# Rescheduling the second layer norm, the FFN weight preparation and the first FC1 start in the hand-synchronised ViT tower kernel

A Trainium2 kernel in raw Bass, reviewed for correctness before it was run.

## The reference

~~~python
import numpy as np
import jax
import jax.numpy as jnp
def _softmax(x, axis=-1):
    return jax.nn.softmax(x, axis=axis)
def _gelu(x):
    return jax.nn.gelu(x, approximate=True)
def _silu(x):
    return jax.nn.silu(x)
def _sigmoid(x):
    return jax.nn.sigmoid(x)
def _layernorm(x, axis=-1, eps=1e-05):
    m = jnp.mean(x, axis=axis, keepdims=True)
    v = jnp.var(x, axis=axis, keepdims=True)
    return (x - m) / jnp.sqrt(v + eps)
def _scatter_add(tgt, idx, src, axis=0):
    return tgt.at[idx].add(src)
def _segment_sum(src, seg, n):
    return jax.ops.segment_sum(src, seg, n)
kernel_name = 'mk_vit_tower_d1_tok_img1024_r4_d0eb12'
def setup_inputs(seed: int=0):
    np.random.seed(seed)
    _w = jnp.asarray
    def _rec_inputs():
        import jax
        import jax.numpy as jnp
        _rk = jax.random.key(seed)
        x = jax.random.uniform(jax.random.fold_in(_rk, 1), (8, 3, 256, 256), jnp.float32, 0.0, 1)
        return x
    x = _rec_inputs()
    def _L0_tok_setup():
        import jax, jax.numpy as jnp
        import numpy as np
        _GRAY_W = (0.2989, 0.587, 0.114)
        key = jax.random.key(seed)
        x = jax.random.uniform(key, (32, 3, 256, 256), dtype=jnp.float32)
        sx = jnp.array([[-3.0, 0.0, 3.0], [-10.0, 0.0, 10.0], [-3.0, 0.0, 3.0]], dtype=jnp.float32)
        scharr = jnp.stack([sx, sx.T])[:, None, :, :]
        return {'x': x, 'scharr': scharr}
    _L0_tok_all = _L0_tok_setup()
    _L0_tok_in = {k: v for k, v in _L0_tok_all.items() if k in ('scharr',)}
    del _L0_tok_all
    def _L0_attn_setup():
        import jax, jax.numpy as jnp
        import numpy as np
        import math
        EMBED = 256
        HEADS = 16
        HEAD_DIM = EMBED // HEADS
        B, N = (2, 512)
        key = jax.random.key(seed)
        ks = jax.random.split(key, 8)
        s = 1.0 / math.sqrt(EMBED)
        Wq = jax.random.uniform(ks[0], (EMBED, EMBED), jnp.float32, -s, s)
        bq = jax.random.uniform(ks[1], (EMBED,), jnp.float32, -s, s)
        Wk = jax.random.uniform(ks[2], (EMBED, EMBED), jnp.float32, -s, s)
        bk = jax.random.uniform(ks[3], (EMBED,), jnp.float32, -s, s)
        Wv = jax.random.uniform(ks[4], (EMBED, EMBED), jnp.float32, -s, s)
        bv = jax.random.uniform(ks[5], (EMBED,), jnp.float32, -s, s)
        Wp = jax.random.normal(ks[6], (HEAD_DIM, HEAD_DIM), jnp.float32)
        x = jax.random.normal(ks[7], (B, N, EMBED), jnp.float32)
        return {'x': x, 'Wq': Wq, 'bq': bq, 'Wk': Wk, 'bk': bk, 'Wv': Wv, 'bv': bv, 'Wp': Wp}
    _L0_attn_all = _L0_attn_setup()
    _L0_attn_in = {k: v for k, v in _L0_attn_all.items() if k in ('Wq', 'bq', 'Wk', 'bk', 'Wv', 'bv', 'Wp')}
    del _L0_attn_all
    def _L0_ffn_setup():
        import jax, jax.numpy as jnp
        import numpy as np
        B, S, H, F, G = (8, 512, 256, 1024, 128)
        EPS = 1e-05
        def _dequant(q, scales, g):
            K, N = q.shape
            w = (q.astype(jnp.float32) - 128.0).reshape(K // g, g, N) * scales[:, None, :]
            return w.reshape(K, N)
        key = jax.random.key(seed)
        ks = jax.random.split(key, 8)
        x = jax.random.normal(ks[0], (B, S, H), dtype=jnp.float32)
        ln_gamma = jnp.ones((H,), jnp.float32)
        ln_beta = jnp.zeros((H,), jnp.float32)
        fc1_q = jax.random.randint(ks[1], (H, F), 0, 64, dtype=jnp.int32)
        fc2_q = jax.random.randint(ks[2], (F, H), 0, 64, dtype=jnp.int32)
        fc1_scales = jax.random.uniform(ks[3], (H // G, F), jnp.float32) * 0.02 + 0.001
        fc2_scales = jax.random.uniform(ks[4], (F // G, H), jnp.float32) * 0.02 + 0.001
        fc1_bias = jax.random.normal(ks[5], (F,), jnp.float32) * 0.02
        fc2_bias = jax.random.normal(ks[6], (H,), jnp.float32) * 0.02
        return {'x': x, 'ln_gamma': ln_gamma, 'ln_beta': ln_beta, 'fc1_q': fc1_q, 'fc1_scales': fc1_scales, 'fc1_bias': fc1_bias, 'fc2_q': fc2_q, 'fc2_scales': fc2_scales, 'fc2_bias': fc2_bias}
    _L0_ffn_all = _L0_ffn_setup()
    _L0_ffn_in = {k: v for k, v in _L0_ffn_all.items() if k in ('ln_gamma', 'ln_beta', 'fc1_q', 'fc1_scales', 'fc1_bias', 'fc2_q', 'fc2_scales', 'fc2_bias')}
    del _L0_ffn_all
    return {'x': x, 'L0_tok_scharr': _L0_tok_in['scharr'], 'L0_attn_Wq': _L0_attn_in['Wq'], 'L0_attn_bq': _L0_attn_in['bq'], 'L0_attn_Wk': _L0_attn_in['Wk'], 'L0_attn_bk': _L0_attn_in['bk'], 'L0_attn_Wv': _L0_attn_in['Wv'], 'L0_attn_bv': _L0_attn_in['bv'], 'L0_attn_Wp': _L0_attn_in['Wp'], 'L0_ffn_ln_gamma': _L0_ffn_in['ln_gamma'], 'L0_ffn_ln_beta': _L0_ffn_in['ln_beta'], 'L0_ffn_fc1_q': _L0_ffn_in['fc1_q'], 'L0_ffn_fc1_scales': _L0_ffn_in['fc1_scales'], 'L0_ffn_fc1_bias': _L0_ffn_in['fc1_bias'], 'L0_ffn_fc2_q': _L0_ffn_in['fc2_q'], 'L0_ffn_fc2_scales': _L0_ffn_in['fc2_scales'], 'L0_ffn_fc2_bias': _L0_ffn_in['fc2_bias']}
def reference(x, L0_tok_scharr, L0_attn_Wq, L0_attn_bq, L0_attn_Wk, L0_attn_bk, L0_attn_Wv, L0_attn_bv, L0_attn_Wp, L0_ffn_ln_gamma, L0_ffn_ln_beta, L0_ffn_fc1_q, L0_ffn_fc1_scales, L0_ffn_fc1_bias, L0_ffn_fc2_q, L0_ffn_fc2_scales, L0_ffn_fc2_bias):
    import jax
    import jax.numpy as jnp
    def _L0_tok_ref(x, scharr):
        import jax, jax.numpy as jnp
        import numpy as np
        _GRAY_W = (0.2989, 0.587, 0.114)
        w = jnp.asarray(_GRAY_W, dtype=x.dtype)
        gray = jnp.einsum('bchw,c->bhw', x, w)[:, None]
        edges = jax.lax.conv_general_dilated(gray, scharr, window_strides=(1, 1), padding='SAME', dimension_numbers=('NCHW', 'OIHW', 'NCHW'))
        abs_edges = jnp.sqrt(jnp.square(edges))
        edge = abs_edges.sum(axis=1) / 2
        return edge
    def _L0_attn_ref(x, Wq, bq, Wk, bk, Wv, bv, Wp):
        import jax, jax.numpy as jnp
        import numpy as np
        import math
        EMBED = 256
        HEADS = 16
        HEAD_DIM = EMBED // HEADS
        B, N = (2, 512)
        Bb, Nn, E = x.shape
        H, D = (HEADS, HEAD_DIM)
        q = (x @ Wq + bq).reshape(Bb, Nn, H, D)
        k = (x @ Wk + bk).reshape(Bb, Nn, H, D)
        v = (x @ Wv + bv).reshape(Bb, Nn, H, D)
        q = jnp.einsum('bnhe,ei->bnhi', q, Wp)
        k = jnp.einsum('bnhe,ei->bnhi', k, Wp)
        scores = jnp.einsum('bnhi,bmhi->bnhm', q, k) / math.sqrt(D)
        attn = jax.nn.softmax(scores, axis=-1)
        out = jnp.einsum('bnhm,bmhe->bnhe', attn, v).reshape(Bb, Nn, E)
        return out
    def _L0_ffn_ref(x, ln_gamma, ln_beta, fc1_q, fc1_scales, fc1_bias, fc2_q, fc2_scales, fc2_bias):
        import jax, jax.numpy as jnp
        import numpy as np
        B, S, H, F, G = (8, 512, 256, 1024, 128)
        EPS = 1e-05
        def _dequant(q, scales, g):
            K, N = q.shape
            w = (q.astype(jnp.float32) - 128.0).reshape(K // g, g, N) * scales[:, None, :]
            return w.reshape(K, N)
        residual = x
        mu = jnp.mean(x, axis=-1, keepdims=True)
        var = jnp.mean(jnp.square(x - mu), axis=-1, keepdims=True)
        h = (x - mu) * jax.lax.rsqrt(var + EPS) * ln_gamma + ln_beta
        hf = h.reshape(-1, H)
        w1 = _dequant(fc1_q, fc1_scales, G)
        y = hf @ w1 + fc1_bias
        y = jax.nn.silu(y)
        w2 = _dequant(fc2_q, fc2_scales, G)
        z = y @ w2 + fc2_bias
        return residual + 0.5 * z.reshape(residual.shape)
    h = _L0_tok_ref(x, L0_tok_scharr)
    h = h + _L0_attn_ref(_layernorm(h, axis=-1), L0_attn_Wq, L0_attn_bq, L0_attn_Wk, L0_attn_bk, L0_attn_Wv, L0_attn_bv, L0_attn_Wp)
    h = h + _L0_ffn_ref(_layernorm(h, axis=-1), L0_ffn_ln_gamma, L0_ffn_ln_beta, L0_ffn_fc1_q, L0_ffn_fc1_scales, L0_ffn_fc1_bias, L0_ffn_fc2_q, L0_ffn_fc2_scales, L0_ffn_fc2_bias)
    return h
_drawn_inputs = setup_inputs
def setup_inputs(seed=0):
    import zlib
    import numpy as np
    out = dict(_drawn_inputs(seed))
    spreads = {'L0_ffn_ln_gamma': (1.0, 0.2), 'L0_ffn_ln_beta': (0.0, 0.1)}
    factors = {}
    for name, (base, spread) in spreads.items():
        noise = np.random.default_rng([zlib.crc32(name.encode()), seed]).standard_normal(out[name].shape)
        drawn = base * np.exp(spread * noise) if base else spread * noise
        out[name] = jnp.asarray(drawn.astype(out[name].dtype))
    for name, factor in factors.items():
        out[name] = (out[name] * factor).astype(out[name].dtype)
    return out
~~~

## The kernel before

This version passed the check below.

Parts that the change does not touch are left out, as marked.

~~~python
import concourse.bass as bass
from concourse import mybir
from contextlib import ExitStack
def vit_tower_kernel(nc, x, scharr, Wq, bq, Wk, bk, Wv, bv, Wp, ln_gamma, ln_beta,
                     fc1_q, fc1_scales, fc1_bias, fc2_q, fc2_scales, fc2_bias, out):
    fp32 = mybir.dt.float32
    fp32r = mybir.dt.float32r
    i32 = mybir.dt.int32
    ALU = mybir.AluOpType
    ACT = mybir.ActivationFunctionType
    AX = mybir.AxisListType
    P = 128
    B, C, N, E = x.shape
    NT = N // P
    KE = E // P
    D = Wp.shape[0]
    HEADS = E // D
    HPT = P // D
    F = fc1_q.shape[1]
    FT = F // P
    PAIRS = B // 2
    COLS = 2 * N
    EPS = 1e-5
    GRAY = (0.2989, 0.587, 0.114)
    Q_SCALE = float(D) ** -0.5
    SPLIT = 3 * D
    HALF = P // 2
    KSTACK = SPLIT + 2
    UNITS = HEADS // 2
    VW = D + 1
    OROWS = 32
    SLOTS = B * UNITS
    AHEAD = 12
    GROUPS = B * 4
    XBUF = 4
    PBUF = 11
    OBUF = 6
    KB = 1024
# ... lines 39 to 117 left out
    ntf = at("ntf", 115, [P, KE, COLS], fp32)
    n3 = [at(f"n3{p}", 123 + 4 * p, [P, NT, 2, E], fp32) for p in range(PAIRS)]
    nt_h = at("nt_h", 99, [P, 2, KE, COLS], fp32r)
    nt_l = at("nt_l", 107, [P, 2, KE, COLS], fp32r)
# ... lines 122 to 125 left out
    qk_dram = nc.dram_tensor("qk_parts", [PAIRS, 2, 2, E, COLS], fp32).ap()
    def otr_of(G):
        r = G % OBUF
        return otr_a[:, r] if r < 4 else otr_b[:, r - 4]
    ctx = ExitStack()
    with ctx:
        def sem(name):
            return ctx.enter_context(nc.semaphore(name))
        bank = [ctx.enter_context(nc.psum_tensor(f"bank{r}", [P, COLS], fp32)) for r in range(8)]
# ... lines 135 to 191 left out
        s_bn = sem("statistics2")
        s_mv2 = sem("moments2")
        s_n3 = sem("n3_ready")
        s_nt = sem("nt_ready")
        s_res = sem("residual_ready")
        s_f1 = sem("fc1_done")
# ... lines 198 to 202 left out
        QKV = [(0, 0), (1, 0), (0, 1), (1, 1), None, None]
        turns = []
        for p in range(-1, PAIRS):
            if p + 1 < PAIRS:
                turns.extend(("tok", p + 1, i) for i in range(2 if p >= 0 else 4))
            if p >= 0:
                turns.extend(("xt", p, kf) for kf in range(KE))
# ... lines 210 to 223 left out
        def wait_read(eng, key):
            n = turn[key]
            eng.wait_ge(s_free[n % 4], n // 4 + 1)
        def filled(key):
            return s_fill[turn[key] % 4]
        def freed(key):
            return s_free[turn[key] % 4]
        Q1_AT_V = {0: 0, 2: 1, 4: 2}
        def neg_after(s):
            b, i = s // UNITS, s % UNITS
            if i in (1, 5) and b + 1 < B:
                return (b + 1, i // 4)
        def out_after(s):
            b, i = s // UNITS - 1, s % UNITS
            if i in (4, 5) and b >= 0:
                return (b, i - 4)
        END = SLOTS + 6
        LATE = SLOTS - AHEAD
        N3_AT = {LATE: (0, 0), LATE + 1: (0, 1)}
        F1_AT = {SLOTS - 6 + i: (i // KE, i % KE) for i in range(6)}
        entries = []
        def head_entries(k):
            entries.extend(("head", k, v) for v in range(2))
        for k in range(6):
            head_entries(k)
        entries.append(("neg", 0, 0))
        for k in range(6, 8):
            head_entries(k)
        entries.append(("neg", 0, 1))
        for k in range(8, AHEAD):
            head_entries(k)
        for s in range(END):
            if s + AHEAD < SLOTS:
                head_entries(s + AHEAD)
            if neg_after(s):
                entries.append(("neg",) + neg_after(s))
            if out_after(s):
                entries.append(("out",) + out_after(s))
            if s in N3_AT:
                entries.append(("n3",) + N3_AT[s])
        for p in range(1, PAIRS):
            entries.extend(("n3", p, kf) for kf in range(KE))
        entry = {key: n for n, key in enumerate(entries)}
        assert len(entry) == len(entries)
        ebank, before, held = {}, {}, {}
        wide = max(n for n, key in enumerate(entries) if key[0] == "head") + 1
        for n, key in enumerate(entries):
            if n < wide:
                r = n % 4
            else:
                r = 1 if key == ("n3", 0, 1) else 0
            ebank[key], before[key] = r, held.get(r, -1)
            held[r] = n
        in_b = [max(n for n, key in enumerate(entries) if ebank[key] == r and not (key[0] == "n3" and key[1] >= 1)) for r in range(4)]
        def entry_bank(key):
            return bank[ebank[key]]
        def wait_entry(eng, key):
            eng.wait_ge(s_ent, entry[key] + 1)
        def wait_room(eng, key):
            if before[key] >= 0:
                eng.wait_ge(s_done, before[key] + 1)
        LN_AT = (23, 39, 55)
        NORM_AT = (28, 48, 60)
        F1_BANKS = (2, 3, 1)
        N3_MADE = {FT * (p - 1) + kf: (p, kf) for p in range(1, PAIRS) for kf in range(KE)}
        N3_READ = {n + 2: key for n, key in N3_MADE.items()}
        block = ctx.enter_context(nc.Block())
        @block.sync
        def _(eng):
            def load_x(b):
                if b >= XBUF:
                    eng.wait_ge(s_gray, b - XBUF + 1)
                eng.dma_start(xr[:, b % XBUF], x[b].rearrange("c (t p) w -> p c t w", p=P)).then_inc(s_x[b % XBUF], 16)
            def store_qk(p, i):
                op, m = QKV[i]
                wait_read(eng, ("qkv", p, i))
                for part, src in enumerate((qk_h, qk_l)):
                    eng.dma_start(qk_dram[p, op, part, m * P:(m + 1) * P, :], src[:, i, :].bitcast(fp32)).then_inc(s_store[i], 16)
            def load_qk(p, m, k):
                r = p % 2
                op, slot, v = k // 6, k // 2 % 3, k % 2
# ... lines 305 to 312 left out
            def pass_neg(b, half):
# ... lines 314 to 317 left out
                for v in range(2):
                    row = HALF * v + SPLIT
                    eng.dma_start(qs[row:row + 2, (b // 2) % 2, half * 4:(half + 1) * 4, cols].bitcast(fp32),
                                  negrow[8 * v:8 * v + 8, half, :].bitcast(fp32)).then_inc(s_nld[half], 16)
            def load_ffn(layer, part):
                q, sc, tiles = ((fc1_q, fc1_scales, KE), (fc2_q, fc2_scales, FT))[layer]
                lo, hi = (part % 2) * tiles // 2, (part % 2 + 1) * tiles // 2
                n = KE * F // tiles
                if part < 2:
                    src = q.rearrange("(k p) n -> p k n", p=P)[:, lo:hi]
                    eng.dma_start(wraw[:, lo * n:hi * n].rearrange("p (k n) -> p k n", k=hi - lo), src).then_inc(s_wraw, 16)
                else:
                    src = sc[lo:hi].rearrange("(a g) n -> a (g n)", a=1).broadcast_to([P, (hi - lo) * n])
                    eng.dma_start(wscale[:, lo * n:hi * n], src).then_inc(s_wraw, 16)
# ... lines 332 to 380 left out
            for s in range(SLOTS):
                if s >= 1 and neg_after(s - 1):
                    pass_neg(*neg_after(s - 1))
                for p in (2, 3):
                    first = UNITS * (2 * p - 3) + 4
                    for m in range(KE):
                        k = s - first - 4 * m
                        if 0 <= k < 4:
                            if k == 0:
                                stored(p, m)
                            eng.wait_ge(s_p2, max(s, UNITS * (2 * p - 3) + 4 * (m + 1)))
                            for i in range(3 * k, 3 * k + 3):
                                load_qk(p, m, i)
                if s in (2, 3, 5, 6):
                    if s == 2:
                        wait_read(eng, ("qkv", PAIRS - 1, 5))
                        for i in range(4):
                            eng.wait_ge(s_store[i], 32 * PAIRS)
                    eng.wait_ge(s_p2, s)
                    load_ffn(0, (2, 3, 5, 6).index(s))
                if s in (24, 25, 26, 27):
                    if s == 24:
                        eng.wait_ge(s_w1f, 2)
                    eng.wait_ge(s_p2, s)
                    load_ffn(1, (24, 25, 26, 27).index(s))
            for p in range(PAIRS):
                for j in range(4):
                    h, b = j // 2, j % 2
                    eng.wait_ge(s_osb, 4 * p + j + 1)
                    eng.dma_start(out[2 * p + b, h * P:(h + 1) * P, :], osb[:, h, b * E:(b + 1) * E]).then_inc(s_out[h], 16)
            for r in range(2):
                eng.wait_ge(s_out[r], 32 * PAIRS)
        @block.gpsimd
        def _(eng):
            chain = [0]
            def link(ins):
                chain[0] += 1
                ins.then_inc(s_pl, 1)
                eng.wait_ge(s_pl, chain[0])
            eng.memset(ident[:], 0.0).then_inc(s_zero, 1)
            eng.memset(masks[:], 0.0).then_inc(s_zero, 1)
            eng.wait_ge(s_zero, 2)
            eng.memset(ones[:], 1.0).then_inc(s_zero, 1)
# ... lines 424 to 429 left out
            for c in range(C):
                for n, q in enumerate((0, 32, 64)):
# ... lines 432 to 434 left out
                    if c < C - 1:
                        link(ins)
                    else:
                        ins.then_inc(s_halom, 1)
                        eng.wait_ge(s_halom, n + 1)
            eng.wait_ge(s_scharr, 16)
            for dy in range(3):
                for dx in range(3):
                    w = s_all[:, 9 + 3 * dy + dx:9 + 3 * dy + dx + 1]
                    dst = bandp[:, dy - 1, dx] if dy else band1[:, dx]
                    ins = eng.tensor_scalar(dst, masks[:, dy], w, 0.5, ALU.mult, ALU.mult)
            link(ins)
            for i in range(2):
                link(eng.tensor_tensor(band1[:], band1[:], bandp[:, i], ALU.add))
            link(eng.tensor_scalar(band_h[:, 1], band1[:], 1.0, 0.0, ALU.mult, ALU.add))
            eng.tensor_tensor(band_l[:, 1], band1[:], band_h[:, 1].bitcast(fp32), ALU.subtract).then_inc(s_band1, 1)
            link(eng.memset(mhalf[:], -0.5))
            eng.memset(vals[:, :, :, 0:HEADS * VW].rearrange("p b t (h v) -> p (b t) h v", v=VW)[:, :, :, D:VW], 1.0).then_inc(s_zero, 1)
            eng.memset(vals[:].rearrange("p b t n -> p (b t) n")[:, :, HEADS * VW:], 0.0).then_inc(s_zero, 1)
# ... lines 454 to 466 left out
            def tok_rstd(p, t):
                js = slice(2 * t, 2 * t + 2)
                eng.wait_ge(s_mv, NT * p + t + 1)
                link(eng.tensor_scalar(vareps[:, js], mv[:, js, 1], EPS, 1.0, ALU.add, ALU.mult))
                eng.tensor_tensor(rstd[:, js], vareps[:, js], mhalf[:, js], ALU.pow).then_inc(s_rstd, 1)
            def split_max(b, half):
                u = 2 * b + half
                eng.wait_ge(s_done, entry[("head", UNITS * b + 4 * half + 3, 1)] + 1)
                if u >= 1:
                    wait_entry(eng, ("neg", (u - 1) // 2, (u - 1) % 2))
                src = negmax[:, b % 2, half * 4:(half + 1) * 4].rearrange("p u v t -> p v t u")
                hi, lo = ([negsplit[:, :, 8 * v + 4 * part:8 * v + 4 * part + 4] for v in range(2)] for part in range(2))
                for v in range(2):
                    ins = eng.tensor_scalar(hi[v].bitcast(fp32r), src[:, v], 1.0, 0.0, ALU.mult, ALU.add)
                link(ins)
                for v in range(2):
                    ins = eng.tensor_tensor(lo[v], src[:, v], hi[v], ALU.subtract)
                ins.then_inc(s_split, 1)
            def add_attention(b, t):
                u = NT * b + t
                eng.wait_ge(s_done, entry[("out", b, t)] + 1)
                h = hid[:, b // 2, t, b % 2, :]
                eng.tensor_tensor(h, h, att[:, u % 2, :], ALU.add).then_inc(s_h2, 1)
            def normalise(p):
                eng.wait_ge(s_mv2, p + 1)
                var = mv[:, :, 1]
                link(eng.tensor_scalar(vareps[:], var, EPS, 1.0, ALU.add, ALU.mult))
                link(eng.tensor_tensor(rstd[:], vareps[:], mhalf[:], ALU.pow))
                link(eng.tensor_tensor(share[:], rstd[:], rstd[:], ALU.mult))
                link(eng.tensor_tensor(share[:], share[:], var, ALU.mult))
                link(eng.tensor_scalar(share[:], share[:], EPS, 1.0, ALU.add, ALU.mult))
                link(eng.tensor_tensor(rstd2[:], share[:], mhalf[:], ALU.pow))
                eng.tensor_tensor(rboth[:], rstd[:], rstd2[:], ALU.mult)
                eng.tensor_scalar(rplus[:, p], rstd[:], 1.0, 1.0, ALU.add, ALU.mult)
                link(eng.tensor_scalar(nmean[:], mv[:, :, 0], -1.0, 0.0, ALU.mult, ALU.add))
                link(eng.tensor_tensor(nshift[:, p], nmean[:], rstd[:], ALU.mult))
                for j in range(4):
                    ins = eng.tensor_scalar(n3[p][:, j // 2, j % 2, :], hid[:, p, j // 2, j % 2, :], nmean[:, j:j + 1], rboth[:, j:j + 1],
                                            ALU.add, ALU.mult)
                ins.then_inc(s_n3, 1)
                eng.wait_ge(s_n3, p + 1)
            def residual(p, j):
                h = hid[:, p, j // 2, j % 2, :]
                link(eng.tensor_scalar(h, h, rplus[:, p, j:j + 1], nshift[:, p, j:j + 1], ALU.mult, ALU.add))
                eng.tensor_tensor(h, h, b2[:], ALU.add).then_inc(s_res, 1)
            def w1_step(i):
                k, i = i // 6, i % 6
                cols = slice(k * F, (k + 1) * F)
                full = w1full[:, cols]
                if i == 0:
                    eng.wait_ge(s_wraw, 16 * 4)
                    link(eng.tensor_scalar(full, wraw[:, cols], -128.0, 1.0, ALU.add, ALU.mult))
                elif i in (1, 2):
                    h = slice((i - 1) * F // 2, i * F // 2)
                    ins = eng.tensor_tensor(full[:, h], full[:, h], wscale[:, cols][:, h], ALU.mult)
                    if i == 1:
                        link(ins)
                    else:
                        ins.then_inc(s_w1f, 1)
                        eng.wait_ge(s_w1f, k + 1)
                elif i == 3:
                    link(eng.tensor_scalar(w1_h[:, k], full, 1.0, 0.0, ALU.mult, ALU.add))
                else:
                    h = slice((i - 4) * F // 2, (i - 3) * F // 2)
                    eng.tensor_tensor(w1_l[:, k, h], full[:, h], w1_h[:, k, h].bitcast(fp32), ALU.subtract).then_inc(s_w1r, 1)
            def w2_step(i):
                k, i = i // 6, i % 6
                cols = slice(k * F, (k + 1) * F)
                full = wraw[:, cols].bitcast(fp32)
                w2h, w2l = (w[:].rearrange("p f e -> p (f e)")[:, cols] for w in (w2_h, w2_l))
                if i == 0:
                    eng.wait_ge(s_wraw, 16 * 8)
                    link(eng.tensor_scalar(full, wraw[:, cols], -128.0, 0.5, ALU.add, ALU.mult))
                elif i in (1, 2):
                    h = slice((i - 1) * F // 2, i * F // 2)
                    link(eng.tensor_tensor(full[:, h], full[:, h], wscale[:, cols][:, h], ALU.mult))
                elif i == 3:
                    link(eng.tensor_scalar(w2h, full, 1.0, 0.0, ALU.mult, ALU.add))
                else:
                    h = slice((i - 4) * F // 2, (i - 3) * F // 2)
                    eng.tensor_tensor(w2l[:, h], full[:, h], w2h[:, h].bitcast(fp32), ALU.subtract).then_inc(s_w2r, 1)
            gray_low(2)
            gray_low(3)
            tok_rstd(0, 0)
            tok_rstd(0, 1)
            tok_rstd(1, 0)
            tok_rstd(1, 1)
            gray_low(4)
            gray_low(5)
            tok_rstd(2, 0)
            tok_rstd(2, 1)
            gray_low(6)
            gray_low(7)
            tok_rstd(3, 0)
            tok_rstd(3, 1)
            split_max(0, 0)
            split_max(0, 1)
            split_max(1, 0)
            w1_at = [s for s in range(8, 28) if s % 8 not in (3, 7)][:12]
            w2_at = [s for s in range(31, 50) if s % 8 not in (3, 7)][:12]
            for s in range(END):
                b = s // UNITS
                if s % UNITS == 7 and b + 2 < B:
                    split_max(b + 2, 0)
                if s % UNITS == 3 and b + 1 < B:
                    split_max(b + 1, 1)
                if out_after(s):
                    add_attention(*out_after(s))
                if s == 9:
                    eng.wait_ge(s_small, 16 * 4)
                    link(eng.tensor_scalar(b2[:], b2[:], 0.5, 0.0, ALU.mult, ALU.add))
                if s in w1_at:
                    w1_step(w1_at.index(s))
                if s in w2_at:
                    w2_step(w2_at.index(s))
                if s in NORM_AT:
                    normalise(NORM_AT.index(s))
            for p in range(PAIRS):
                if p == 2:
                    normalise(PAIRS - 1)
                for j in range(4):
                    residual(p, j)
        @block.vector
        def _(eng):
            chain = [0]
            def link(ins):
                chain[0] += 1
                ins.then_inc(s_dv, 1)
                eng.wait_ge(s_dv, chain[0])
            eng.memset(unused[:], 0.0).then_inc(s_cleared, 1)
            eng.memset(halo_x[:], 0.0).then_inc(s_cleared, 1)
            eng.memset(halo_b[:].bitcast(fp32), 0.0).then_inc(s_border, 1)
            for g in (gray_h, gray_l):
                for c in (0, E + 1):
                    eng.memset(g[:].rearrange("p a t b e -> p (a t b) e")[:, :, c:c + 1].bitcast(fp32), 0.0).then_inc(s_border, 1)
            eng.wait_ge(s_scharr, 16)
            eng.wait_ge(s_masks, 3)
            for dy in range(3):
                for dx in range(3):
                    w = s_all[:, 3 * dy + dx:3 * dy + dx + 1]
                    if dy == 0:
                        ins = eng.tensor_scalar(band[:, dx], masks[:, dy], w, None, ALU.mult)
                    else:
                        ins = eng.scalar_tensor_tensor(out=band[:, dx], in0=masks[:, dy], scalar=w,
                                                       in1=band[:, dx], op0=ALU.mult, op1=ALU.add)
                link(ins)
            link(eng.tensor_scalar(band_h[:, 0], band[:], 0.5, None, ALU.mult))
# ... lines 614 to 616 left out
            def gray_add(b):
                g = gray[:, b % 2]
                eng.wait_ge(s_gray0, b + 1)
                link(eng.scalar_tensor_tensor(out=g, in0=xr[:, b % XBUF, 1], scalar=GRAY[1], in1=g, op0=ALU.mult, op1=ALU.add))
                eng.scalar_tensor_tensor(out=g, in0=xr[:, b % XBUF, 2], scalar=GRAY[2], in1=g, op0=ALU.mult, op1=ALU.add).then_inc(s_gray, 1)
            def gray_low(b):
                p = b // 2
# ... lines 624 to 630 left out
            for t in range(NT):
                dy = 2 if t == 0 else 0
                ins = eng.tensor_tensor(halo_p[:, t], halo_m[:, t].unsqueeze(1).broadcast_to([P, 2, 3]),
                                        s_all[:].rearrange("p (k a) -> p k a", k=2)[:, :, 3 * dy:3 * dy + 3], ALU.mult)
            link(ins)
            link(eng.tensor_reduce(halo_w[:], halo_p[:].rearrange("p t k x -> p (t k) x"), AX.X, ALU.add))
            link(eng.tensor_scalar(halo_wh[:], halo_w[:], 0.5, None, ALU.mult))
            link(eng.scalar_tensor_tensor(out=halo_wl[:], in0=halo_w[:], scalar=0.5, in1=halo_wh[:].bitcast(fp32),
# ... lines 639 to 641 left out
            for t in range(NT):
                edge = P - 1 if t == 0 else 0
                ins = eng.tensor_copy(halo_b[:, t, :, edge], halo_wh[0:96, 2 * t:2 * t + 2].bitcast(fp32))
            link(ins)
            for t in range(NT):
                edge = P - 1 if t == 0 else 0
                ins = eng.tensor_copy(halo_b[32:64, t, :, edge], halo_wl[32:64, 2 * t:2 * t + 2])
            ins.then_inc(s_halo_b, 1)
# ... lines 650 to 660 left out
            def weights(op):
                scale = Q_SCALE if op == 0 else 1.0
                eng.wait_ge(s_fold, op + 1)
                folded = bank[2 + op][:, :].rearrange("p (k n) -> p k n", k=KE)
# ... lines 665 to 670 left out
            def edges(p, t):
                wait_read(eng, ("tok", p, 2 * t))
                wait_read(eng, ("tok", p, 2 * t + 1))
                h = hid[:, p, t].rearrange("p b e -> p (b e)")
                eng.tensor_tensor(h, h, absd[:, t], ALU.add).then_inc(s_edges, 1)
            def moments(src, st, m, done, js=range(4)):
                for j in js:
# ... lines 678 to 682 left out
            def tok_moments(p, t):
                eng.wait_ge(s_edges, NT * p + t + 1)
                moments(hid[:, p], stats, mv, s_mv, (2 * t, 2 * t + 1))
            def tok_normalise(p, t):
                eng.wait_ge(s_rstd, NT * p + t + 1)
                if p >= 1 and t == 0:
                    wait_filled(eng, ("xt", p - 1, KE - 1))
                for j in (2 * t, 2 * t + 1):
                    ins = eng.tensor_scalar(xn[:, j // 2, j % 2, :], hid[:, p, j // 2, j % 2, :], mv[:, j, 0:1], rstd[:, j:j + 1],
                                            ALU.subtract, ALU.mult)
                ins.then_inc(s_xn, 1)
# ... lines 694 to 697 left out
            def qkv_out(p, i):
                key = ("qkv", p, i)
                if QKV[i] is None:
                    b = 2 * p + i - 4
                    wait_filled(eng, key)
                    for t in range(NT):
                        dst = vals[:, b, t, 0:HEADS * VW].rearrange("p (h v) -> p h v", v=VW)[:, :, 0:D]
                        src = turn_bank(key)[:, t * E:(t + 1) * E].rearrange("p (h d) -> p h d", d=D)
                        ins = eng.tensor_tensor(dst, src, bv2[:, t].rearrange("p (h d) -> p h d", d=D), ALU.add)
                        if t == 0:
                            link(ins)
                    ins.then_inc(freed(key), 1)
                else:
                    op, m = QKV[i]
                    eng.wait_ge(s_hi, 6 * p + 2 + i + 1)
                    eng.scalar_tensor_tensor(out=qk_l[:, i], in0=turn_bank(key)[:, :], scalar=qk_bias[:, op, m:m + 1],
                                             in1=qk_h[:, i].bitcast(fp32), op0=ALU.add, op1=ALU.subtract).then_inc(freed(key), 1)
            def largest(k):
                b, u = k // UNITS, k % UNITS
# ... lines 717 to 729 left out
            def scale_out(b, t):
# ... lines 731 to 737 left out
                eng.tensor_tensor(att[:, u % 2, :].rearrange("p (h d) -> p h d", d=D), v[:, :, 0:D],
                                  recip[:, t].unsqueeze(2).broadcast_to([P, HEADS, D]), ALU.mult).then_inc(s_done, 1)
            def moments2(p, j):
                if j < 4:
                    eng.wait_ge(s_h2, 2 * NT * (p + 1))
                    eng.bn_stats(stats[:, j, :], hid[:, p, j // 2, j % 2, :]).then_inc(s_bn, 1)
                else:
                    eng.wait_ge(s_bn, 4 * (p + 1))
                    if p >= 1:
                        eng.wait_ge(s_n3, p)
                    for j in range(4):
                        ins = eng.bn_aggr(mv[:, j, :], stats[:, j, :])
                    ins.then_inc(s_mv2, 1)
            def nt_parts(p, kf):
                key = ("n3", p, kf)
                wait_entry(eng, key)
                if p == 0 and kf == 0:
# ... lines 755 to 760 left out
                if p >= 1:
                    eng.wait_ge(s_nt, KE * p)
                eng.tensor_scalar(ntf[:, kf], entry_bank(key)[:, :], gamma[:, kf:kf + 1], beta[:, kf:kf + 1], ALU.mult, ALU.add).then_inc(s_done, 1)
                eng.wait_ge(s_done, entry[key] + 1)
                link(eng.tensor_copy(nt_h[:, p % 2, kf], ntf[:, kf]))
                eng.tensor_tensor(nt_l[:, p % 2, kf], ntf[:, kf], nt_h[:, p % 2, kf].bitcast(fp32), ALU.subtract).then_inc(s_nt, 1)
            def y_low(n):
                p, f = n // FT, n % FT
                eng.wait_ge(s_silu, n + 1)
                eng.tensor_tensor(y_l[:, p % 2, f], yf[:, n % 2], y_h[:, p % 2, f].bitcast(fp32), ALU.subtract).then_inc(s_y, 1)
            def add_residual(p, j):
# ... lines 772 to 774 left out
                if p >= 1 and b == 0:
                    eng.wait_ge(s_out[h], 32 * p)
                eng.tensor_tensor(osb[:, h, b * E:(b + 1) * E], bank[4 + j][:, 0:E], hid[:, p, h, b, :], ALU.add).then_inc(s_osb, 1)
            edges(0, 0)
            tok_moments(0, 0)
# ... lines 780 to 785 left out
            for p in range(PAIRS):
# ... lines 787 to 791 left out
                if more:
# ... lines 793 to 797 left out
                    tok_normalise(p + 1, 0)
                else:
                    largest(3)
                for i in range(6):
# ... lines 802 to 812 left out
                            largest(4 + i)
            neg_rows(0, 1)
            for k in range(8, AHEAD):
                largest(k)
            for s in range(END):
                if s + AHEAD < SLOTS:
                    largest(s + AHEAD)
                if neg_after(s):
                    neg_rows(*neg_after(s))
                if out_after(s):
                    scale_out(*out_after(s))
                for p, first in enumerate(LN_AT):
                    if first <= s < first + 5:
                        moments2(p, s - first)
                if s in N3_AT:
                    nt_parts(*N3_AT[s])
            for n in range(PAIRS * FT):
                y_low(n)
                if n in range(1, 6):
                    moments2(PAIRS - 1, n - 1)
                if n in N3_READ:
                    nt_parts(*N3_READ[n])
                if n >= FT and n % FT == 1:
                    for j in range(4):
                        add_residual(n // FT - 1, j)
            for j in range(4):
                add_residual(PAIRS - 1, j)
        @block.scalar
        def _(eng):
            eng.wait_ge(s_cleared, 1)
            eng.activation(unused[:], unused[:], ACT.Copy)
            eng.wait_ge(s_cleared, 2)
            for t in range(NT):
                row = P if t == 0 else P - 1
                for dx in range(3):
                    lo, hi = max(0, 1 - dx), E - max(0, dx - 1)
                    first = 3 * t + dx
                    eng.dma_start(halo_x[first:first + 6 * C - 5:6, :, lo:hi],
                                  x[:, :, row, lo + dx - 1:hi + dx - 1].rearrange("b c w -> c b w")).then_inc(s_halo, 16)
            def gray_scale(b):
                eng.wait_ge(s_x[b % XBUF], 16 * (b // XBUF + 1))
                if 2 <= b < 4:
                    eng.wait_ge(s_glv, b - 1)
                elif b >= 4:
                    eng.wait_ge(s_glp, b - 3)
                eng.activation(gray[:, b % 2], xr[:, b % XBUF, 0], ACT.Copy, scale=GRAY[0]).then_inc(s_gray0, 1)
# ... lines 859 to 867 left out
            def edge(p, i):
# ... lines 869 to 871 left out
                if i % 2 == 0:
                    if p >= 1:
                        eng.wait_ge(s_edges, NT * (p - 1) + t + 1)
                    dst = absd[:, t]
                else:
                    dst = hid[:, p, t].rearrange("p b e -> p (b e)")
                eng.activation(dst, turn_bank(key)[:, :], ACT.Abs).then_inc(freed(key), 1)
            def xt_high(p, kf):
# ... lines 880 to 933 left out
            for p in range(PAIRS):
# ... lines 935 to 955 left out
                qk_high(p, 3)
            for s in range(SLOTS + 3):
                if s < SLOTS:
                    exp_head(2 * s)
                    exp_head(2 * s + 1)
# ... lines 961 to 968 left out
        def _(eng):
            def product(dst, pairs, more_after=False, first=True):
                steps = [(l, r) for (lh, ll), (rh, rl) in pairs for l, r in ((lh, rh), (ll, rh), (lh, rl))]
                for i, (l, r) in enumerate(steps):
                    ins = eng.matmul(dst, l, r, start=first and i == 0, stop=i == len(steps) - 1 and not more_after)
                return ins
            def tok(p, i):
# ... lines 976 to 980 left out
                if i == 0:
                    if p == 0:
                        eng.wait_ge(s_glv, 2)
                    else:
                        eng.wait_ge(s_glp, 2 * p)
                dst = turn_bank(key)[:, :].rearrange("p (b e) -> p b e", b=2)
# ... lines 987 to 1004 left out
            def qkv(p, i):
# ... lines 1006 to 1010 left out
                if QKV[i] is None:
                    bb = i - 4
                    for t in range(NT):
                        c = (NT * bb + t) * P
                        ins = product(turn_bank(key)[:, t * E:(t + 1) * E],
                                      [((xt_h[:, kf, c:c + P], xt_l[:, kf, c:c + P]), (wqk_h[:, kf, 2 * E:], wqk_l[:, kf, 2 * E:]))
                                       for kf in range(KE)])
                else:
                    op, m = QKV[i]
                    c = op * E + m * P
# ... lines 1021 to 1056 left out
            def attend(G, t):
                b, g = G // 4, G % 4
                if t == 0:
                    eng.wait_ge(s_exp, 4 * (G + 1))
                    if G == 0:
                        eng.wait_ge(s_zero, 5)
                        wait_read(eng, last_turns[3])
                        for i in (4, 5):
                            wait_read(eng, ("qkv", PAIRS - 1, i))
                    else:
                        eng.wait_ge(s_ot, G)
                for j in range(4):
# ... lines 1069 to 1081 left out
                key = ("out", b, t)
                wait_room(eng, key)
                eng.wait_ge(s_ot, 4 * (b + 1))
                for g in range(4):
                    ins = eng.transpose(entry_bank(key)[:, g * P:(g + 1) * P], otr_of(4 * b + g)[:, t * P:(t + 1) * P], ident[:])
                ins.then_inc(s_ent, 1)
            def n3_transposed(p, kf):
                key = ("n3", p, kf)
                wait_room(eng, key)
                eng.wait_ge(s_n3, p + 1)
                for j in range(4):
                    ins = eng.transpose(entry_bank(key)[:, j * P:(j + 1) * P], n3[p][:, j // 2, j % 2, kf * P:(kf + 1) * P], ident[:])
                ins.then_inc(s_ent, 1)
            def fc1(n, ks_=range(KE)):
                p, f = n // FT, n % FT
                r = F1_BANKS[n % 3]
                if ks_[0] == 0:
                    if f == 0:
                        eng.wait_ge(s_nt, KE * (p + 1))
                        eng.wait_ge(s_w1r, 4)
                    if n < 3:
                        eng.wait_ge(s_done, in_b[r] + 1)
                    else:
                        eng.wait_ge(s_silu, n - 2)
                for k in ks_:
                    ins = product(bank[r][:, :], [((w1_h[:, k, f * P:(f + 1) * P], w1_l[:, k, f * P:(f + 1) * P]),
                                                   (nt_h[:, p % 2, k], nt_l[:, p % 2, k]))], more_after=k < KE - 1, first=k == 0)
                if ks_[-1] == KE - 1:
                    ins.then_inc(s_f1, 1)
            def fc2(p, f, js=range(4)):
                eng.wait_ge(s_y, FT * p + f + 1)
                if f == 0 and p == 0:
                    eng.wait_ge(s_w2r, 4)
                    eng.wait_ge(s_exp, B * HEADS)
                    eng.wait_ge(s_ot, GROUPS)
                for j in js:
                    if f == 0 and p >= 1:
                        eng.wait_ge(s_osb, 4 * (p - 1) + j + 1)
                    rows = slice(j * P, (j + 1) * P)
                    ins = product(bank[4 + j][:, 0:E], [((y_h[:, p % 2, f, rows], y_l[:, p % 2, f, rows]), (w2_h[:, f], w2_l[:, f]))],
                                  more_after=f < FT - 1, first=f == 0)
                    if f == FT - 1:
                        ins.then_inc(s_f2, 1)
            eng.wait_ge(s_ident, 1)
# ... lines 1126 to 1149 left out
            for p in range(PAIRS):
# ... lines 1151 to 1156 left out
                if more:
                    tok(p + 1, 2)
                    tok(p + 1, 3)
                else:
                    scores_by_query(3)
                if p == 0:
# ... lines 1163 to 1175 left out
            for s in range(END):
                if s < SLOTS:
                    scores_by_key(s)
                if s + AHEAD < SLOTS:
                    scores_by_query(s + AHEAD)
                if neg_after(s):
# ... lines 1182 to 1184 left out
                if 0 <= s - 3 < 2 * GROUPS:
                    attend((s - 3) // 2, (s - 3) % 2)
                if s in N3_AT:
                    n3_transposed(*N3_AT[s])
                if s in F1_AT:
                    n, k = F1_AT[s]
# ... lines 1191 to 1202 left out
_INS = ['x', 'L0_tok_scharr', 'L0_attn_Wq', 'L0_attn_bq', 'L0_attn_Wk', 'L0_attn_bk', 'L0_attn_Wv', 'L0_attn_bv', 'L0_attn_Wp',
        'L0_ffn_ln_gamma', 'L0_ffn_ln_beta', 'L0_ffn_fc1_q', 'L0_ffn_fc1_scales', 'L0_ffn_fc1_bias', 'L0_ffn_fc2_q',
        'L0_ffn_fc2_scales', 'L0_ffn_fc2_bias']
def kernel(**inputs):
# ... lines 1207 to 1212 left out
    for name in _INS:
        a = _np.ascontiguousarray(inputs[name])
        arrays[f"in_{name}"] = a
        args.append(nc.dram_tensor(f"in_{name}", a.shape, _mybir.dt.from_np(a.dtype), kind="ExternalInput").ap())
    args.append(nc.dram_tensor("out_0", (8, 256, 256), _mybir.dt.float32, kind="ExternalOutput").ap())
# ... lines 1218 to 1221 left out
~~~

## The change

The change spreads background GpSimd work evenly over the attention slots. `normalise` is cut into six short steps, and the `w1`, `w2` and first `normalise` steps share one list of spare slots. Statistics for pair 2, and their normalisation, move into the FFN tail, where pair 3's already stood, and there each pair is prepared just before it is needed. The second FFN weight load starts three slots earlier, the first normalised transposes move to slots 56 and 57, and FC1 waits for each half of its input separately.

~~~diff
--- before.py
+++ after.py
@@ -238,9 +238,9 @@
             if i in (4, 5) and b >= 0:
                 return (b, i - 4)
         END = SLOTS + 6
         LATE = SLOTS - AHEAD
-        N3_AT = {LATE: (0, 0), LATE + 1: (0, 1)}
+        N3_AT = {SLOTS - 8: (0, 0), SLOTS - 7: (0, 1)}
         F1_AT = {SLOTS - 6 + i: (i // KE, i % KE) for i in range(6)}
         entries = []
         def head_entries(k):
             entries.extend(("head", k, v) for v in range(2))
@@ -281,10 +281,9 @@
             eng.wait_ge(s_ent, entry[key] + 1)
         def wait_room(eng, key):
             if before[key] >= 0:
                 eng.wait_ge(s_done, before[key] + 1)
-        LN_AT = (23, 39, 55)
-        NORM_AT = (28, 48, 60)
+        LN_AT = (SLOTS - 24, SLOTS - 10)
         F1_BANKS = (2, 3, 1)
         N3_MADE = {FT * (p - 1) + kf: (p, kf) for p in range(1, PAIRS) for kf in range(KE)}
         N3_READ = {n + 2: key for n, key in N3_MADE.items()}
         block = ctx.enter_context(nc.Block())
@@ -397,13 +396,13 @@
                         for i in range(4):
                             eng.wait_ge(s_store[i], 32 * PAIRS)
                     eng.wait_ge(s_p2, s)
                     load_ffn(0, (2, 3, 5, 6).index(s))
-                if s in (24, 25, 26, 27):
-                    if s == 24:
+                if s in (21, 22, 23, 24):
+                    if s == 21:
                         eng.wait_ge(s_w1f, 2)
                     eng.wait_ge(s_p2, s)
-                    load_ffn(1, (24, 25, 26, 27).index(s))
+                    load_ffn(1, s - 21)
             for p in range(PAIRS):
                 for j in range(4):
                     h, b = j // 2, j % 2
                     eng.wait_ge(s_osb, 4 * p + j + 1)
@@ -486,26 +485,34 @@
                 u = NT * b + t
                 eng.wait_ge(s_done, entry[("out", b, t)] + 1)
                 h = hid[:, b // 2, t, b % 2, :]
                 eng.tensor_tensor(h, h, att[:, u % 2, :], ALU.add).then_inc(s_h2, 1)
-            def normalise(p):
-                eng.wait_ge(s_mv2, p + 1)
+            def normalise(p, i):
                 var = mv[:, :, 1]
-                link(eng.tensor_scalar(vareps[:], var, EPS, 1.0, ALU.add, ALU.mult))
-                link(eng.tensor_tensor(rstd[:], vareps[:], mhalf[:], ALU.pow))
-                link(eng.tensor_tensor(share[:], rstd[:], rstd[:], ALU.mult))
-                link(eng.tensor_tensor(share[:], share[:], var, ALU.mult))
-                link(eng.tensor_scalar(share[:], share[:], EPS, 1.0, ALU.add, ALU.mult))
-                link(eng.tensor_tensor(rstd2[:], share[:], mhalf[:], ALU.pow))
-                eng.tensor_tensor(rboth[:], rstd[:], rstd2[:], ALU.mult)
-                eng.tensor_scalar(rplus[:, p], rstd[:], 1.0, 1.0, ALU.add, ALU.mult)
-                link(eng.tensor_scalar(nmean[:], mv[:, :, 0], -1.0, 0.0, ALU.mult, ALU.add))
-                link(eng.tensor_tensor(nshift[:, p], nmean[:], rstd[:], ALU.mult))
-                for j in range(4):
-                    ins = eng.tensor_scalar(n3[p][:, j // 2, j % 2, :], hid[:, p, j // 2, j % 2, :], nmean[:, j:j + 1], rboth[:, j:j + 1],
-                                            ALU.add, ALU.mult)
-                ins.then_inc(s_n3, 1)
-                eng.wait_ge(s_n3, p + 1)
+                if i == 0:
+                    eng.wait_ge(s_mv2, p + 1)
+                    link(eng.tensor_scalar(vareps[:], var, EPS, 1.0, ALU.add, ALU.mult))
+                    link(eng.tensor_tensor(rstd[:], vareps[:], mhalf[:], ALU.pow))
+                elif i == 1:
+                    link(eng.tensor_tensor(share[:], rstd[:], rstd[:], ALU.mult))
+                    link(eng.tensor_tensor(share[:], share[:], var, ALU.mult))
+                    link(eng.tensor_scalar(share[:], share[:], EPS, 1.0, ALU.add, ALU.mult))
+                elif i == 2:
+                    link(eng.tensor_tensor(rstd2[:], share[:], mhalf[:], ALU.pow))
+                elif i == 3:
+                    eng.tensor_tensor(rboth[:], rstd[:], rstd2[:], ALU.mult)
+                    eng.tensor_scalar(rplus[:, p], rstd[:], 1.0, 1.0, ALU.add, ALU.mult)
+                    link(eng.tensor_scalar(nmean[:], mv[:, :, 0], -1.0, 0.0, ALU.mult, ALU.add))
+                    link(eng.tensor_tensor(nshift[:, p], nmean[:], rstd[:], ALU.mult))
+                else:
+                    for j in (2 * i - 8, 2 * i - 7):
+                        ins = eng.tensor_scalar(n3[p][:, j // 2, j % 2, :], hid[:, p, j // 2, j % 2, :], nmean[:, j:j + 1], rboth[:, j:j + 1],
+                                                ALU.add, ALU.mult)
+                    if i == 4:
+                        link(ins)
+                    else:
+                        ins.then_inc(s_n3, 1)
+                        eng.wait_ge(s_n3, p + 1)
             def residual(p, j):
                 h = hid[:, p, j // 2, j % 2, :]
                 link(eng.tensor_scalar(h, h, rplus[:, p, j:j + 1], nshift[:, p, j:j + 1], ALU.mult, ALU.add))
                 eng.tensor_tensor(h, h, b2[:], ALU.add).then_inc(s_res, 1)
@@ -561,10 +568,9 @@
             tok_rstd(3, 1)
             split_max(0, 0)
             split_max(0, 1)
             split_max(1, 0)
-            w1_at = [s for s in range(8, 28) if s % 8 not in (3, 7)][:12]
-            w2_at = [s for s in range(31, 50) if s % 8 not in (3, 7)][:12]
+            spare = [s for s in range(8, SLOTS - 8) if s % 8 in (0, 1, 2, 5, 6)]
             for s in range(END):
                 b = s // UNITS
                 if s % UNITS == 7 and b + 2 < B:
                     split_max(b + 2, 0)
@@ -574,19 +580,25 @@
                     add_attention(*out_after(s))
                 if s == 9:
                     eng.wait_ge(s_small, 16 * 4)
                     link(eng.tensor_scalar(b2[:], b2[:], 0.5, 0.0, ALU.mult, ALU.add))
-                if s in w1_at:
-                    w1_step(w1_at.index(s))
-                if s in w2_at:
-                    w2_step(w2_at.index(s))
-                if s in NORM_AT:
-                    normalise(NORM_AT.index(s))
+                if s in spare:
+                    n = spare.index(s)
+                    if n < 12:
+                        w1_step(n)
+                    elif n < 24:
+                        w2_step(n - 12)
+                    else:
+                        normalise(0, n - 24)
+                if SLOTS - 5 <= s < SLOTS - 2:
+                    for i in range(2):
+                        normalise(1, 2 * (s - SLOTS + 5) + i)
             for p in range(PAIRS):
-                if p == 2:
-                    normalise(PAIRS - 1)
                 for j in range(4):
                     residual(p, j)
+                if p + 2 < PAIRS:
+                    for i in range(6):
+                        normalise(p + 2, i)
         @block.vector
         def _(eng):
             chain = [0]
             def link(ins):
@@ -827,10 +839,11 @@
                 if s in N3_AT:
                     nt_parts(*N3_AT[s])
             for n in range(PAIRS * FT):
                 y_low(n)
-                if n in range(1, 6):
-                    moments2(PAIRS - 1, n - 1)
+                for p in range(2, PAIRS):
+                    if n in range(6 * p - 11, 6 * p - 6):
+                        moments2(p, n - 6 * p + 11)
                 if n in N3_READ:
                     nt_parts(*N3_READ[n])
                 if n >= FT and n % FT == 1:
                     for j in range(4):
@@ -1096,15 +1109,16 @@
                 p, f = n // FT, n % FT
                 r = F1_BANKS[n % 3]
                 if ks_[0] == 0:
                     if f == 0:
-                        eng.wait_ge(s_nt, KE * (p + 1))
                         eng.wait_ge(s_w1r, 4)
                     if n < 3:
                         eng.wait_ge(s_done, in_b[r] + 1)
                     else:
                         eng.wait_ge(s_silu, n - 2)
                 for k in ks_:
+                    if f == 0:
+                        eng.wait_ge(s_nt, KE * p + k + 1)
                     ins = product(bank[r][:, :], [((w1_h[:, k, f * P:(f + 1) * P], w1_l[:, k, f * P:(f + 1) * P]),
                                                    (nt_h[:, p % 2, k], nt_l[:, p % 2, k]))], more_after=k < KE - 1, first=k == 0)
                 if ks_[-1] == KE - 1:
                     ins.then_inc(s_f1, 1)
~~~

## The check

The check is the build for the chip, then a run in the instruction-level simulator with its race detector on. The run must end, and the outputs must be finite and agree with the reference within bounds. The ways it can end:

A. it passes
B. a data race: two accesses to the same memory (SBUF, PSUM or DRAM) that nothing orders, a PSUM bank conflict among them
C. a semaphore race: a wait that different increments can meet, or an increment or clear that is not ordered with a wait and can change what the wait sees
D. deadlock or hang: instructions wait on each other for ever, whether the build finds the cycle, the simulator stops, or the run times out
E. NaN or inf turns up in an output or on the way
F. wrong values: finite, but they differ from the reference by more than the check allows
G. a read of memory that was never written or still holds another tile's data, or an access out of bounds
H. the build refuses the kernel: no space, an operand or instruction that the hardware rules do not allow, or a check of the builder such as low-precision accumulation
I. the chip stops the program with an error

## The review, before the run

Constants: SLOTS=64, END=70, PAIRS=4, FT=8, KE=2.

**Spare slots.** `spare` holds five slots in each of six batches, 30 in all: 12 for w1, 12 for w2 and 6 for `normalise(0, ·)`. w1 runs at slots 8 to 25, w2 at 26 to 45 and normalise at 46, 48, 49, 50, 53, 54. No step is lost.

**wraw/wscale reuse.** Sync at slot 21 waits `s_w1f` >= 2. `w1_step(8)` raises it at GpSimd slot 21, after the last read of `wscale`; both `wraw` reads were linked earlier. That GpSimd step needs vector and PE only through slot 21. They need `pass_neg` up to (2,1), issued at sync slot 14, and pair 2's `load_qk` for m = 0, issued at slots 12 to 15. There is no cycle. `w2_step(0)` waits `16 * 8`; the last load is issued at sync slot 24.

**Entries and banks.** PE and vector both follow head, neg, out, n3 within a slot, matching `entries`. After the last head, out(5,·), neg(7,1) and n3(0,0) use bank 0, and n3(0,1) uses bank 1. `before` and `in_b` are recomputed from the list, so `fc1(2)` on bank 1 still waits for n3(0,1) to be evacuated.

**FC1 waits.** For f=0 the waits are `KE * p + k + 1`: 1,2 / 3,4 / 5,6 / 7,8. Vector raises `s_nt` in exactly that order. Later f values follow on the same PE queue.

**normalise split.** Every read after a write is still linked. `rboth` and `rplus` are covered by the later `nmean` link, as before. Steps 4 and 5 cover j=0,1 and 2,3. `s_n3` rises once per pair, and `mv` is protected by `eng.wait_ge(s_n3, p)`.

**Deadlock in slots 40 to 63.**
- moments2(0) runs at 40 to 44 and normalise(0) at 46 to 54; PE waits for `s_n3` at 56.
- moments2(1) runs at 54 to 58. Its aggregate needs `s_n3` >= 1, reached at GpSimd slot 54.
- normalise(1) runs at 59 to 61 and needs vector slot 58.

**Deadlock in the tail.**
- moments2(2) runs at n=1..5 and needs `s_h2` >= 12 and `s_n3` >= 2.
- normalise(2) follows `residual(0)`, which waits for nothing; the n3(2) transposes are keyed to n=8 and 9.
- moments2(3) runs at n=7..11 and needs `s_n3` >= 3. normalise(3) follows `residual(1)`, and n3(3) is keyed to n=16.
- `s_bn` counts are 4, 8, 12, 16. Each residual follows its own pair's normalise.

No circular wait appears.

**Aliased space.** The writes to `n3` and `nt_*` move later than before, so earlier occupants are at least as well ordered. `w2_h` and `w2_l` are written about four slots earlier, but still after `s_wraw` and hence after the token-phase waits at sync slot 2. The address map is not fully visible.

**Least trusted place: `stats` between pairs 2 and 3.** Vector's `bn_aggr` for pair 2 reads `stats[:, 0]` at n=5. `bn_stats` for pair 3 overwrites it at n=7. Between them are only `y_low(6)` and `y_low(7)`, with no self-wait. Their `s_silu` waits lead back, through the two-deep `yf`, most likely to `y_low(5)`, which precedes that `bn_aggr`. The `s_h2` >= 16 wait also proves nothing here. Only vector program order separates this write from the earlier read. At n=8 and later the `s_y` path does cover it.

The old schedule put linked `scale_out` calls in between. The VectorE page of the Trainium skill documents the same-engine hazard for a read after a write. This is the opposite direction on a strict FIFO engine with two long instructions in between, so the data is right. A detector that demands semaphores for same-engine write-after-read would still report it. The existing self-wait `eng.wait_ge(s_nt, KE * p)` before `ntf` is reused shows that the author sometimes guards this direction.

**Numerics.** The formulas are unchanged.

Chances: A 0.54, B 0.34, C 0.02, D 0.04, E 0.01, F 0.02, G 0.01, H 0.01, I 0.01.

Forecast: A.

## The result

The version failed with a data race.

~~~text
RaceCondition: Single-core race (core 0)
WRITE(stats_51) without proper synchronization with prior op READ(stats_51) which is DVE instruction #366, but this WRITE is only synchronized with DVE instructions through #365.
Prior Instruction I-1676 : DVE BNStatsAggregate wait:S[n3_ready]>=2 out=[dt.float32@mv_52_set:[[8, 128], [1, 2]]] in=[dt.float32@stats_51_set:[[24, 128], [1, 6]]] 
Current Instruction I-1685 : DVE BNStats wait:S[attention_added]>=16 out=[dt.float32@stats_51_set:[[24, 128], [1, 6]]] in=[dt.float32@hid_49_set+3072:[[4096, 128], [1, 256]]]  update:S[statistics2]++1
~~~

## The repair

A later version passed the same check. Against the failing version:

~~~diff
--- before.py
+++ after.py
@@ -391,23 +391,24 @@
                             for i in range(3 * k, 3 * k + 3):
                                 load_qk(p, m, i)
                 if s in (2, 3, 5, 6):
                     if s == 2:
                         wait_read(eng, ("qkv", PAIRS - 1, 5))
                         for i in range(4):
                             eng.wait_ge(s_store[i], 32 * PAIRS)
                     eng.wait_ge(s_p2, s)
                     load_ffn(0, (2, 3, 5, 6).index(s))
-                if s in (21, 22, 23, 24):
-                    if s == 21:
+                if s in (23, 24):
+                    if s == 23:
                         eng.wait_ge(s_w1f, 2)
                     eng.wait_ge(s_p2, s)
-                    load_ffn(1, s - 21)
+                    load_ffn(1, 2 * s - 46)
+                    load_ffn(1, 2 * s - 45)
             for p in range(PAIRS):
                 for j in range(4):
                     h, b = j // 2, j % 2
                     eng.wait_ge(s_osb, 4 * p + j + 1)
                     eng.dma_start(out[2 * p + b, h * P:(h + 1) * P, :], osb[:, h, b * E:(b + 1) * E]).then_inc(s_out[h], 16)
             for r in range(2):
                 eng.wait_ge(s_out[r], 32 * PAIRS)
         @block.gpsimd
         def _(eng):
@@ -579,22 +580,24 @@
                 if out_after(s):
                     add_attention(*out_after(s))
                 if s == 9:
                     eng.wait_ge(s_small, 16 * 4)
                     link(eng.tensor_scalar(b2[:], b2[:], 0.5, 0.0, ALU.mult, ALU.add))
                 if s in spare:
                     n = spare.index(s)
                     if n < 12:
                         w1_step(n)
-                    elif n < 24:
-                        w2_step(n - 12)
-                    else:
-                        normalise(0, n - 24)
+                    elif 13 <= n < 25:
+                        w2_step(n - 13)
+                    elif n >= 25:
+                        normalise(0, n - 25)
+                        if s == spare[-1]:
+                            normalise(0, 5)
                 if SLOTS - 5 <= s < SLOTS - 2:
                     for i in range(2):
                         normalise(1, 2 * (s - SLOTS + 5) + i)
             for p in range(PAIRS):
                 for j in range(4):
                     residual(p, j)
                 if p + 2 < PAIRS:
                     for i in range(6):
                         normalise(p + 2, i)
@@ -746,18 +749,20 @@
                 v = entry_bank(key)[:, :].rearrange("p (h r) -> p h r", r=OROWS)
                 link(eng.reciprocal(recip[:, t], v[:, :, D]))
                 if u >= 2:
                     eng.wait_ge(s_h2, u - 1)
                 eng.tensor_tensor(att[:, u % 2, :].rearrange("p (h d) -> p h d", d=D), v[:, :, 0:D],
                                   recip[:, t].unsqueeze(2).broadcast_to([P, HEADS, D]), ALU.mult).then_inc(s_done, 1)
             def moments2(p, j):
                 if j < 4:
                     eng.wait_ge(s_h2, 2 * NT * (p + 1))
+                    if p >= 1:
+                        eng.wait_ge(s_mv2, p)
                     eng.bn_stats(stats[:, j, :], hid[:, p, j // 2, j % 2, :]).then_inc(s_bn, 1)
                 else:
                     eng.wait_ge(s_bn, 4 * (p + 1))
                     if p >= 1:
                         eng.wait_ge(s_n3, p)
                     for j in range(4):
                         ins = eng.bn_aggr(mv[:, j, :], stats[:, j, :])
                     ins.then_inc(s_mv2, 1)
             def nt_parts(p, kf):
~~~

## Which parts matter

Each of these was run through the same check:

- only the part of the repair at lines 400 to 404 (from `if s in (21, 22, 23, 24):`) of the failing version: failed with a data race, as before
- only the part of the repair at lines 588 to 591 (from `elif n < 24:`) of the failing version: failed with a data race, as before
- only the part of the repair at lines 755 to 755 (from `eng.bn_stats(stats[:, j, :], hid[:, p, j // 2, j % 2, :]).then_inc(s_b`) of the failing version: passed the check

## Why

**The fault.** `moments2` keeps its statistics in one buffer, `stats`, for all pairs. `bn_stats` writes `stats[:, j, :]`, and `bn_aggr` reads it when `j` is 4. The write waits only with `eng.wait_ge(s_h2, 2 * NT * (p + 1))`, a count of GpSimd's attention adds. That says nothing about whether the previous pair's `bn_aggr` has finished reading.

**The two instructions.** The prior read waits for `n3_ready` >= 2, which is `eng.wait_ge(s_n3, p)` with p = 2. It has no offset in `stats` or `mv`, so it is the j = 0 aggregate of pair 2. The write waits for `attention_added` >= 16. With NT = 2, 2 * 2 * (p + 1) = 16 gives p = 3. Its `hid` offset of 3072 is 3 * 1024, which is pair 3 with j = 0. Both touch slice 0 of `stats`.

**When they run.** The new loop uses `range(6 * p - 11, 6 * p - 6)`.
- Pair 2 takes n = 1 to 5, with its aggregates at n = 5.
- Pair 3 takes n = 7 to 11, with its first `bn_stats` at n = 7.
- After the aggregates, Vector has only `y_low(6)` and `y_low(7)` before that write. `nt_parts` falls at n = 2, 3, 10, 11, 18 and 19, and `add_residual` first at n = 9.

`y_low` waits for `s_silu` and has no wait on Vector's own work. The message says the write is ordered only through DVE instruction #365, one before the read at #366. Apart from waits, `y_low(5)` comes directly before those aggregates in code order. That fits an order arriving through the two-deep `yf`, but the ScalarE lines that would confirm it are left out.

**Why the earlier schedule passed.** There pair 2's aggregates ran at s = 59 and pair 3's first `bn_stats` at n = 1. `scale_out` ran in between at s = 60, 61, 68 and 69. Each call contains `link(eng.reciprocal(recip[:, t], v[:, :, D]))`, and `link` makes Vector wait for its own completion. The buffer was therefore guarded by accident. In the failing version the other reuses still have such a call between them. Pair 0 to 1 (s = 44 to s = 54) has `scale_out` at 45, 52 and 53. Pair 1 to 2 (s = 58 to n = 1) has it at 60, 61, 68 and 69. Only pair 2 to 3 lost it.

**The repair.** The lines that matter are `if p >= 1:` and `eng.wait_ge(s_mv2, p)` before `bn_stats`. `s_mv2` rises on the last of a pair's four aggregates, so a count of p means that pair p - 1 is done with `stats`. The wait comes after that increment in Vector's own order, so it cannot deadlock. This part alone passed the check. It is a real ordering, tied to the reader of the buffer, and it no longer depends on what else sits in between.

The regrouped `load_ffn` calls (`if s in (23, 24):`) and the shifted `w2_step` and `normalise` slots (`elif 13 <= n < 25:`) have nothing to do with it. Each alone still failed with a data race. They change only when sync and GpSimd work is done.

**Not settled.** The tool reports only the j = 0 overlap. Whether the j = 1 to 3 writes were ordered through the `s_y` path depends on lines left out. Moving pair 3's statistics behind an existing link would probably also pass; not run.

## On a chip

Harm on a chip looks unlikely, but nothing shown proves it: no chip run is given. The Trainium skill's page on VectorE calls for a semaphore where a read follows a write on that engine and reports that one intervening op removed the stale reads it measured; here a write follows a read with two `y_low` instructions between them on a strict FIFO engine. That this opposite direction is safe is an inference.

## The review in hindsight

The review found the exact place: `stats`, pair 2's `bn_aggr` at n = 5, pair 3's `bn_stats` at n = 7, and an order that reaches only `y_low(5)`. It even wrote "A detector that demands semaphores for same-engine write-after-read would still report it." It then forecast A, with 0.34 on B.

The step that went wrong was to let "so the data is right" decide the forecast. That phrase answers whether a strict FIFO engine would corrupt the buffer. The check runs a race detector, which asks whether a wait orders the two accesses. The review named the case in which the detector reports it, but without support held it likelier that program order on one engine would be accepted.

The code offered evidence the other way, and the review quoted it. `eng.wait_ge(s_nt, KE * p)` stands before `ntf` is overwritten, and only Vector raises `s_nt`, so it is a self-wait guarding a write after a read. The review also noted that "The old schedule put linked `scale_out` calls in between". The passing version was therefore no evidence that unlinked reuse of `stats` is accepted. Those two facts, set beside its own sentence that "Only vector program order separates this write from the earlier read", pointed to B.

The rest of its trace, including the closing of the deadlock suspicions, is not contradicted by any run.

## What to carry to other kernels

When work is moved to another place in a hand-synchronised schedule, list each buffer it reuses and find the wait that orders the new write after the last read, on the same engine too. An unrelated linked instruction may have been supplying that order, and the move can take it away. Tie the overwrite to a semaphore raised by the buffer's own last reader, as `eng.wait_ge(s_mv2, p)` does here. Program order on one engine did not satisfy the race detector.
